# A change to a kernel

A Trainium2 kernel in raw Bass. Each change is traced through the code before it is run; then its result is given, and at the end why.

## The inputs

From the reference program:

~~~python
kernel_name = 'mk_decoder_postln_d1_seqx_r8_4dee4f'
~~~

The reference program's inputs, by name, type and shape:

~~~text
x: float32 [16, 56, 128]
ctx_768: float32 [16, 1500, 96]
L0_attn_in_proj_w: float32 [128, 288]
L0_attn_conv_w: float32 [4, 1, 288]
L0_attn_conv_b: float32 [288]
L0_attn_theta: float32 [1, 1, 32, 4, 4]
L0_attn_decay_slopes: float32 [28]
L0_attn_anchor_slopes: float32 [4]
L0_attn_score_scale: float32 [32]
L0_attn_deriv_logits: float32 [3]
L0_attn_norm_scale: float32 [32]
L0_attn_W_re: float32 [16, 4]
L0_attn_W_im: float32 [16, 4]
L0_attn_out_proj_w: float32 [128, 128]
L0_xattn_Wq: float32 [128, 128]
L0_xattn_bq: float32 [128]
L0_xattn_Wk: float32 [96, 128]
L0_xattn_bk: float32 [128]
L0_xattn_Wv: float32 [96, 128]
L0_xattn_bv: float32 [128]
L0_ffn_Wr: float32 [8, 128]
L0_ffn_br: float32 [8]
L0_ffn_W1: float32 [8, 512, 128]
L0_ffn_b1: float32 [8, 512]
L0_ffn_W2: float32 [8, 128, 512]
L0_ffn_b2: float32 [8, 128]
L0_ffn_gamma: float32 [128]
L0_ffn_beta: float32 [128]
~~~

## The kernel

This version passes the check below. Parts that the changes do not touch are left out, as marked.

~~~python
from contextlib import ExitStack
from math import log, pi, sqrt
import numpy as np
import concourse.bass as bass
from concourse import mybir
ALU = mybir.AluOpType
ACT = mybir.ActivationFunctionType
AX = mybir.AxisListType
F32 = mybir.dt.float32
F16 = mybir.dt.float16
U32 = mybir.dt.uint32
B, L, D = 16, 56, 128
K, H, M = 32, 4, 4
TAPS = 4
SK, DC = 1500, 96
E, F = 8, 512
T = B * L
HALVES = 2
HB = B // HALVES
HW = HB * L
PAIRS = B // 2
PT = 2 * L
PPH = PAIRS // HALVES
GAP = 64
GT = GAP + L
KP, KC = 125, 12
SN = 500
SB = SK // SN
FC = F // 128
HT = 128
WS = 16.0
MAGIC = 1.5 * 2.0 ** 23
LN_EPS = 1e-5
V_DOWN = 20
FIRST = [("w_in", 3 * D), ("conv_b", 3), ("theta", M), ("slope", 1), ("dist", L), ("score_scale", 1), ("deriv", 3)]
SMALL = [("norm_scale", 2 * M), ("w_ri", 2 * M * H), ("group_mask", D), ("ident", D), ("w_out", D), ("w_q", D), ("b_q", 1),
         ("w_k", DC + 1), ("w_v", D), ("w_r", E), ("b_r", E), ("gamma", D), ("beta", D), ("b_1", E * FC),
         ("b_2", D), ("iota", E)]
def places(names):
    at, n = {}, 0
    for name, width in names:
        at[name] = (n, n + width)
        n += width
    return at, n
class Own:
    def __init__(self, eng, sem):
        self.eng, self.sem, self.base, self.n = eng, sem, 0, 0
    def turn(self, base):
        self.base, self.n = base, 0
    def mark(self, ins):
        ins.then_inc(self.sem, 1)
        self.n += 1
        return self.base + self.n
    def need(self, value):
        self.eng.wait_ge(self.sem, value)
def decoder_kernel(nc, x_T, x_tok, ctx, ctx_T, first, conv_w, small, w_1, w_2, out):
    with ExitStack() as stack:
        def sb(name, shape, dt=F32):
            return stack.enter_context(nc.sbuf_tensor(name, shape, dt))
        def sem(name):
            return stack.enter_context(nc.semaphore(name))
        bank = stack.enter_context(nc.psum_tensor("bank", [128, 8, 512], F32))
# ... lines 63 to 67 left out
        def par(name, rows=128):
            a, b = at1[name] if name in at1 else at2[name]
            return (first_sb if name in at1 else small_sb)[0:rows, a:b]
# ... lines 71 to 75 left out
        reset = sb("reset", [128, M * HW])
# ... lines 77 to 84 left out
        x1 = sb("x1", [PT, PAIRS, D])
# ... lines 86 to 119 left out
        mv = sb("mv", [PT, PAIRS, 2])
        lnv = sb("lnv", [PT, PAIRS])
        rstd = sb("rstd", [PT, PAIRS])
# ... lines 123 to 131 left out
        hh = terms[:, 0:nh // 2].bitcast(F16).rearrange("p (s f j t) -> p s f j t", s=2, f=FC, j=PAIRS)
        hl = sums[:, 0:nh // 2].bitcast(F16).rearrange("p (s f j t) -> p s f j t", s=2, f=FC, j=PAIRS)
        carrier = sb("carrier", [128, 1])
        b1_now = sb("b1_now", [128, 2, FC])
        logit = sb("logit", [PT, PAIRS, E])
        top = sb("top", [PT, PAIRS, 8])
        topi = sb("topi", [PT, PAIRS, 8], U32)
        topf = sb("topf", [PT, PAIRS, 2])
        tsm = sb("tsm", [PT, 6, PAIRS])
        rw = sb("rw", [PT, PAIRS, E])
        rws = sb("rws", [PT, PAIRS, E])
        rwT = sb("rwT", [E, T])
        nmr = sb("nmr", [PT, PPH])
        acc = xtok
        s_in = sem("first_params_loaded")
        s_cw = [sem(f"conv_weights_loaded_{g}") for g in range(3)]
        s_xT = [sem(f"x_transposed_loaded_{c}") for c in range(HALVES)]
        s_par = sem("small_params_loaded")
        s_xtok = sem("x_tokens_loaded")
        s_ctx = [sem(f"ctx_loaded_{s}") for s in range(2)]
        s_ctxT = [sem(f"ctxT_loaded_{s}") for s in range(2)]
        s_w = [sem(f"expert_weights_loaded_{s}") for s in range(4)]
        s_cst = sem("constants_set")
        s_ones = sem("context_ones_set")
        s_convw = sem("conv_folded")
# ... lines 157 to 159 left out
        s_warm = sem("ones_for_warming")
# ... lines 161 to 184 left out
        own_v, own_a, own_g = sem("vector_own"), sem("scalar_own"), sem("gpsimd_own")
# ... lines 186 to 191 left out
        a_res, a_rstd, a_x2 = sem("attended_stats_ready"), sem("attend_rstd_ready"), sem("x2_ready")
        a_x2t, a_x2T, a_x2s = sem("x2_turned"), sem("x2T_ready"), sem("x2_split")
        m_wl = sem("expert_weights_split")
        m_log, m_logit, m_e = sem("logits_done"), sem("routing_dve"), sem("routing_exp")
        m_rw, m_rt, m_rwT = (sem("router_weights_ready"), sem("router_weights_turned"),
                              sem("router_weights_T_ready"))
        m_l1, m_relu, m_hl = sem("hidden_done"), sem("relu_done"), sem("hidden_split")
        m_b1, m_x2b = sem("b1_ready"), sem("x2_plus_beta_ready")
        m_l2, m_acc = sem("expert_out_done"), sem("expert_out_added")
        m_pad = sem("hidden_pads_set")
        mo_v = sem("vector_experts_own")
        f_bias = sem("final_bias_ready")
        f_var, f_rstd, f_out = sem("final_variance_ready"), sem("final_rstd_ready"), sem("final_ready")
        s_store = sem("stored")
        block = stack.enter_context(nc.Block())
        VALUE, GATE, SCORE = range(3)
        Z_ORDER = [(0, VALUE), (0, SCORE), (1, VALUE), (1, SCORE), (0, GATE), (1, GATE)]
        Z = {cg: n for n, cg in enumerate(Z_ORDER)}
        Y_BANK, SS_BANK, O_BANK, T_BANK = (6, 4), (7, 5), (3, 6), (6, 6)
        def part(e, n):
            return (n % FC, n // FC) if isinstance(e, int) and e == 0 else (n // HALVES, n % HALVES)
        C_EPS, C_HALFPI, C_FACTOR, C_ONE = range(4)
        @block.sync
        def _(sp_):
            sp_.dma_start(first_sb[:], first).then_inc(s_in, 16)
            def taps(g):
                sp_.dma_start(convw_sb[:, g].rearrange("p k n -> p (k n)"),
                              conv_w[g * TAPS * D:(g + 1) * TAPS * D].partition_broadcast(128)).then_inc(s_cw[g], 16)
            taps(VALUE)
            def tokens(c):
                sp_.dma_start(xpad[:, c * HB:(c + 1) * HB], x_T[:, c * HB:(c + 1) * HB]).then_inc(s_xT[c], 16)
            tokens(0)
            taps(SCORE)
            tokens(1)
            taps(GATE)
            sp_.dma_start(small_sb[:], small).then_inc(s_par, 16)
            sp_.dma_start(xtok[:], x_tok).then_inc(s_xtok, 16)
            def ctx_pair(i, s):
                for j in range(2):
                    sp_.dma_start(ctxT_slot[0:DC, s, j, :], ctx_T[2 * i + j]).then_inc(s_ctxT[s], 16)
            def ctx_rows(i, s):
                for j in range(2):
                    sp_.dma_start(ctx_slot[:, s, j],
                                  ctx[2 * i + j]).then_inc(s_ctx[s], 16)
            def load_w(which, e, s):
                src = (w_1, w_2)[which][e]
                sp_.dma_start(w_raw[:, s, which, :], src).then_inc(s_w[2 * which + s], 16)
            for s in range(2):
                ctx_pair(s, s)
                ctx_rows(s, s)
            for s in range(2):
                load_w(0, s, s)
                load_w(1, s, s)
            def next_ctx(i, s):
                sp_.wait_ge(a_s, i + 2)
                ctx_pair(i + 3, 1 - s)
                sp_.wait_ge(a_pv, i + 1)
                ctx_rows(i + 2, s)
            sp_.wait_ge(a_s, 1)
            ctx_pair(2, 0)
            with sp_.Fori(0, PAIRS // 2 - 2) as t:
                next_ctx(2 * t, 0)
                next_ctx(2 * t + 1, 1)
            next_ctx(PAIRS - 4, 0)
            sp_.wait_ge(a_pv, PAIRS - 2)
            ctx_rows(PAIRS - 1, 1)
            with sp_.Fori(0, E // 2 - 1) as t:
                for s in range(2):
                    for which in range(2):
                        sp_.wait_ge(m_wl, 4 * t + 2 * s + 1 + which)
                        load_w(which, 2 * t + s + 2, s)
            for half in range(HALVES):
                w = slice(half * PPH, (half + 1) * PPH)
                sp_.wait_ge(f_out, half + 1)
                sp_.dma_start(out[:, w, :], x1[:, w, :]).then_inc(s_store, 16)
            sp_.wait_ge(s_store, 16 * HALVES)
        @block.tensor
        def _(pe):
            def keep_warm(n):
                for _ in range(n):
                    mm = pe.matmul(bank[:, O_BANK[0], 0:HW // 2], reset[:, 0:D], reset[:, 0:HW // 2], start=True,
                                   stop=True)
                return mm
            pe.wait_ge(s_warm, 1)
            keep_warm(5).then_inc(s_warm, 1)
            for c, g in Z_ORDER:
                if g == VALUE:
                    pe.wait_ge(s_xT[c], 16)
                pe.wait_ge(s_convw, (VALUE, SCORE, GATE).index(g) + 1)
                for k in range(TAPS):
                    mm = pe.matmul(bank[:, Z[c, g], 0:HW], w_conv[:, g, k, :],
                                   xpad[:, HB * c:HB * (c + 1), k:k + L], start=(k == 0), stop=(k == TAPS - 1))
                mm.then_inc(s_z, 1)
            def group_sums(c, n):
                pe.wait_ge(s_blk, 1)
                pe.wait_ge(s_sum, 3 * c + 1 + n)
                if c and n == 0:
                    pe.wait_ge(s_gate, 2)
                for j in range(n * M, n * M + M):
                    mm = pe.matmul(bank[:, Y_BANK[c], 0:HW], w_blk[:, j, :], sums[:, j * HW:(j + 1) * HW],
                                   start=(j == 0), stop=(j == 2 * M - 1))
                mm.then_inc(s_y, 1)
            def group_squares(c, first, last):
                for j in range(first, last):
                    if j % M == 0:
                        pe.wait_ge(s_sq, 2 * c + 1 + j // M)
                    mm = pe.matmul(bank[:, SS_BANK[c], 0:HW], par("group_mask"), squares[:, j * HW:(j + 1) * HW],
                                   start=(j == 0), stop=(j == 2 * M - 1))
                if last == 2 * M:
                    mm.then_inc(s_ss, 1)
            def project_out(c):
                pe.wait_ge(s_yg, c + 1)
                for j in range(PPH):
                    mm = pe.matmul(bank[0:PT, O_BANK[c], j * D:(j + 1) * D], y_gated[:, c, j * PT:(j + 1) * PT],
                                   par("w_out"), start=True, stop=True)
                mm.then_inc(s_o, 1)
            def turn_x1(c):
                pe.wait_ge(s_x1, c + 1)
                for j in range(PPH):
                    mm = pe.transpose(bank[:, T_BANK[c], j * PT:(j + 1) * PT], x1[:, c * PPH + j, :],
                                      ident[0:PT, 0:PT])
                mm.then_inc(s_x1t, 1)
            group_sums(0, 0)
            group_squares(0, 0, M)
# ... lines 316 to 320 left out
            def query(i):
                pe.matmul(bank[:, 7, 0:PT], par("w_q"), x1T[:, bass.ds(i * PT, PT)],
                          start=True, stop=True).then_inc(a_q, 1)
            def query_keys(i):
                pe.wait_ge(a_qsb, i + 1)
                pe.matmul(bank[0:DC + 1, 7, 128:128 + PT], par("w_k"), q_sb[:], start=True, stop=True).then_inc(a_qk, 1)
            def scores(i, s, turn):
                pe.wait_ge(a_qksb, i + 1)
                pe.wait_ge(s_ctxT[s], turn)
                for j, rows in ((0, GAP), (1, L)):
                    for n in range(SB):
                        mm = pe.matmul(bank[j * GAP:j * GAP + rows, n, 0:SN], qk_sb[:, j * L:j * L + rows],
                                       ctxT_slot[:, s, j, n * SN:(n + 1) * SN], start=True, stop=True)
                mm.then_inc(a_s, 1)
            def turn_weights(s, third):
                for c in range(4 * third, 4 * third + 4):
                    mm = pe.transpose(bank[0:KP, 3 + third, (c % 4) * GT:(c % 4 + 1) * GT],
                                      exp_sb[s][:, c * KP:(c + 1) * KP], ident[0:GT, 0:GT])
                mm.then_inc(a_t, 1)
            def context_sum(i, s, turn):
                pe.wait_ge(a_et, 3 * i + 3)
                pe.wait_ge(s_ctx[s], turn)
                for j, rows in ((0, GAP), (1, L)):
                    for c in range(KC):
                        mm = pe.matmul(bank[j * GAP:j * GAP + rows, 6, 0:DC],
                                       expT_sb[:, c, j * GAP:j * GAP + rows], ctx_slot[:, s, j, c, :],
                                       start=(c == 0), stop=(c == KC - 1))
                mm.then_inc(a_pv, 1)
            def turn_sum(i):
                pe.wait_ge(a_u, i + 1)
                pe.transpose(bank[0:DC + 1, 7, 256:256 + GT], u_sb[:], ident[0:GT, 0:GT]).then_inc(a_ut, 1)
            def values(i):
                pe.wait_ge(a_utsb, i + 1)
                pe.matmul(bank[0:PT, 6, 128:128 + D], uT_sb[:], par("w_v", DC + 1), start=True,
                          stop=True).then_inc(a_r, 1)
            def turn_x2(i):
                pe.wait_ge(a_x2, i + 1)
                pe.transpose(bank[:, 7, 384:384 + PT], x2_now[:], ident[0:PT, 0:PT]).then_inc(a_x2t, 1)
            def attend_turn(i, s, ctxT_next, ctx_last, stage=2, more=True, last=False):
                pe.wait_ge(a_exp, i + 1)
                if not last:
# ... lines 362 to 404 left out
            attend_turn(1, 1, 64, 32, stage=1)
            with pe.Fori(1, PAIRS // 2 - 1) as t:
                attend_turn(2 * t, 0, 32 * t + 32, 32 * t)
                attend_turn(2 * t + 1, 1, 32 * t + 64, 32 * t + 32)
            attend_turn(PAIRS - 2, 0, 16 * PAIRS, 16 * PAIRS - 32, more=False)
            attend_turn(PAIRS - 1, 1, None, 16 * PAIRS, more=False, last=True)
            def hidden(e, s, n):
                f, c = part(e, n)
                for k, (w, x) in enumerate(((w1h, x2h), (w1h, x2l), (w1l, x2h))):
                    mm = pe.matmul(bank[:, n % 4, 0:HW], w[:, s, f * 128:(f + 1) * 128],
                                   x[:, c * HW:(c + 1) * HW], start=(k == 0), stop=(k == 2))
                mm.then_inc(m_l1, 1)
            def outs(e, s, n):
                half = n // 2
                if n == 0:
                    pe.wait_ge(m_wl, 2 * e + 2)
                    pe.wait_ge(m_hl, 8 * e + 8)
                if n % 2 == 0:
                    pe.wait_ge(m_acc, 2 * e + 1 + half)
                for i in (2 * n, 2 * n + 1):
                    j = i % PPH
                    for f in range(FC):
                        for k, (h_, w_) in enumerate(((hh, w2h), (hh, w2l), (hl, w2h))):
                            mm = pe.matmul(bank[:, 4 + 2 * s + half, j * D:(j + 1) * D], h_[:, s, f, i, :],
                                           w_[:, s, f, :], start=(f == 0 and k == 0), stop=(f == FC - 1 and k == 2))
                if n % 2:
                    mm.then_inc(m_l2, 1)
            def logits(i):
                return pe.matmul(bank[0:PT, 4, i * E:(i + 1) * E], x2T[:, i * PT:(i + 1) * PT], par("w_r"),
                                 start=True, stop=True)
            pe.wait_ge(m_wl, 1)
            pe.wait_ge(a_x2s, PAIRS)
            hidden(0, 0, 0)
            hidden(0, 0, 1)
            pe.wait_ge(a_vr, PAIRS - 1)
            context_sum(PAIRS - 1, 1, 16 * PAIRS)
            pe.wait_ge(a_x2T, PAIRS - 1)
            turn_x2(PAIRS - 2)
# ... lines 443 to 453 left out
            for n in range(4, 8):
                pe.wait_ge(m_relu, n - 3)
                hidden(0, 0, n)
            pe.wait_ge(m_rw, 1)
            for i in range(PAIRS):
                mm = pe.transpose(bank[0:E, 4 + i // PPH, (i % PPH) * PT:(i % PPH + 1) * PT], rw[:, i, :],
                                  ident[0:PT, 0:PT])
            mm.then_inc(m_rt, 1)
            pe.wait_ge(m_rwT, 1)
            for i in range(PAIRS):
                mm = pe.matmul(bank[0:PT, 6 + i // PPH, (i % PPH) * D:(i % PPH + 1) * D],
                               rwT[:, i * PT:(i + 1) * PT], par("b_2", E), start=True, stop=True)
            mm.then_inc(m_l2, 2)
            def expert_turn(e, s):
                pe.wait_ge(m_wl, 2 * e + 3)
                for n in range(4):
                    for k in (2 * n, 2 * n + 1):
                        pe.wait_ge(m_relu, 8 * e + k + 5)
                        hidden(e + 1, 1 - s, k)
                    outs(e, s, n)
            pe.wait_ge(m_pad, 2)
            with pe.Fori(0, E // 2 - 1) as t:
                expert_turn(2 * t, 0)
                expert_turn(2 * t + 1, 1)
            expert_turn(E - 2, 0)
            for n in range(4):
                outs(E - 1, 1, n)
        @block.scalar
        def _(act):
            own = Own(act, own_a)
            act.preload_act_table_set("natural_log_exp_and_others")
            act.wait_ge(s_sd, 1)
            nc.scalar.activation(sp[:, 1:2], sp[:, 0:1], ACT.Exp, scale=-1.0).then_inc(s_sp, 1)
            nc.scalar.activation(dsm[:, 4:7], dsm[:, 0:3], ACT.Exp).then_inc(s_sp, 1)
            act.wait_ge(s_sp, 1)
            act.wait_ge(s_cst, 1)
            nc.scalar.activation(sp[:, 2:3], sp[:, 1:2], ACT.Ln, bias=cst[:, C_ONE:C_ONE + 1]).then_inc(s_sp, 1)
            act.wait_ge(s_sd, 2)
            nc.scalar.activation(time_w[:], par("dist"), ACT.Exp, scale=sp[:, 3:4]).then_inc(s_sp, 1)
            act.wait_ge(s_in, 16)
            def read_values(c):
                act.wait_ge(s_z, Z[c, VALUE] + 1)
                nc.scalar.activation(xv[:, c, :], bank[:, Z[c, VALUE], 0:HW], ACT.Identity,
                                     bias=par("conv_b")[:, 0:1]).then_inc(s_xv, 1)
            def read_scores(c):
                act.wait_ge(s_z, Z[c, SCORE] + 1)
                act.wait_ge(s_sd, 3)
                nc.scalar.activation(sc[:, c, :], bank[:, Z[c, SCORE], 0:HW], ACT.Identity, bias=sbias[:],
                                     scale=par("score_scale")).then_inc(s_sc, 1)
            def exponentials(c):
                act.wait_ge(s_score, c + 1)
                nc.scalar.activation(sc[:, c, :], sc[:, c, :], ACT.Exp).then_inc(s_p, 1)
            def read_gates(c):
                act.wait_ge(s_z, Z[c, GATE] + 1)
                gr = own.mark(nc.scalar.activation(xg[:, c, :], bank[:, Z[c, GATE], 0:HW], ACT.Identity,
                                                   bias=par("conv_b")[:, 1:2]))
                own.need(gr)
                nc.scalar.activation(gate[:, c, :], xg[:, c, :], ACT.Tanh, scale=0.5).then_inc(s_gate, 1)
            def cosines(c):
                act.wait_ge(s_phase, c + 1)
                a = own.mark(nc.scalar.activation(pc[c], ph[c], ACT.Abs))
                own.need(a)
                nc.scalar.activation(pc[c], pc[c], ACT.Sin, scale=-1.0,
                                     bias=cst[:, C_HALFPI:C_HALFPI + 1]).then_inc(s_trig, 1)
            def sines(c):
                nc.scalar.activation(ph[c], ph[c], ACT.Sin).then_inc(s_trig, 1)
            def square(c, n):
                act.wait_ge(s_sum, 3 * c + 1 + n)
                if c:
                    act.wait_ge(s_ss, c)
                w = slice(n * M * HW, (n + 1) * M * HW)
                nc.scalar.activation(squares[:, w], sums[:, w], ACT.Square).then_inc(s_sq, 1)
            def factor(c):
                act.wait_ge(s_v, c + 1)
                a = own.mark(nc.scalar.activation(sc[:, c, :], sc[:, c, :], ACT.Ln, scale=2.0 ** -V_DOWN))
                own.need(a)
                nc.scalar.activation(sc[:, c, :], sc[:, c, :], ACT.Exp, scale=-0.5,
                                     bias=cst[:, C_FACTOR:C_FACTOR + 1]).then_inc(s_f, 1)
            def inv_std(own_, var, tmp, to, done):
                a = own_.mark(nc.scalar.activation(tmp, var, ACT.Ln, bias=cst[0:PT, C_EPS:C_EPS + 1]))
                own_.need(a)
                nc.scalar.activation(to, tmp, ACT.Exp, scale=-0.5).then_inc(done, 1)
            def mix_inv_std(c):
                w = slice(c * PPH, (c + 1) * PPH)
                act.wait_ge(s_var, c + 1)
                inv_std(own, mv[:, w, 1], lnv[:, w], rstd[:, w], s_rstd)
            def x1T_copy(c):
                act.wait_ge(s_x1t, c + 1)
                nc.scalar.copy(x1T[:, c * HW:(c + 1) * HW], bank[:, T_BANK[c], 0:HW]).then_inc(s_x1T, 1)
# ... lines 543 to 566 left out
            def queries(i):
                act.wait_ge(a_q, i + 1)
                nc.scalar.activation(q_sb[:], bank[:, 7, 0:PT], ACT.Identity, bias=qbias[:],
                                     scale=1.0 / sqrt(D)).then_inc(a_qsb, 1)
            def weights_exp(i, s):
                act.wait_ge(a_max, i + 1)
                nc.scalar.activation(exp_sb[s].rearrange("q (n k) -> q n k", n=SB), bank[0:GT, 0:SB, 0:SN], ACT.Exp,
                                     bias=neg_max[0:GT, :], accum_out=den[:, s:s + 1]).then_inc(a_exp, 1)
            def turned_sum(i):
                act.wait_ge(a_ut, i + 1)
                nc.scalar.copy(uT_sb[:].rearrange("d (j l) -> d j l", j=2),
                               bank[0:DC + 1, 7, 256:256 + 2 * GAP].rearrange("d (j l) -> d j l", j=2)[:, :, 0:L]
                               ).then_inc(a_utsb, 1)
            def attended_inv_std(i):
                act.wait_ge(a_res, i + 1)
                inv_std(loop, mv[:, 0, 1:2], lnv[:, 0:1], rstd[:, 0:1], a_rstd)
            def attend_turn(i, s, first=False, second=False, more=True, last=False):
                if second:
                    x1T_copy(1)
# ... lines 586 to 610 left out
            def relu(e, s, n):
                f, c = part(e, n)
                if n == 0:
                    act.wait_ge(m_b1, e + 1)
                act.wait_ge(m_l1, 8 * e + n + 1)
                nc.scalar.activation(hh[:, s, f, c * PPH:(c + 1) * PPH, 0:PT], bank[:, n % 4, 0:HW]
                                     .rearrange("p (j t) -> p j t", j=PPH), ACT.Relu, scale=1.0 / WS,
                                     bias=b1_now[:, s, f:f + 1])
            def relu_again(e, s, n, wait=True):
                f, c = part(e, n)
                if wait:
                    act.wait_ge(m_hl, 8 * e + n - 3)
                nc.scalar.activation(hid[:, n % 4, :], bank[:, n % 4, 0:HW], ACT.Relu, scale=1.0 / WS,
                                     bias=b1_now[:, s, f:f + 1]).then_inc(m_relu, 1)
            def b1_copy(e, s):
                a = at2["b_1"][0]
                nc.scalar.copy(b1_now[:, s, :], small_sb[:, bass.ds(a + FC * e, FC)]).then_inc(m_b1, 1)
            def first_relu(n):
                relu(0, 0, n)
                relu_again(0, 0, n, wait=n > 3)
# ... lines 631 to 639 left out
            for n in range(4, 8):
                first_relu(n)
            def expert_turn(e, s):
                b1_copy(e, s)
                for n in range(2 * FC):
                    if n == 0:
                        act.wait_ge(m_l2, 2 * e)
                    relu(e, s, n)
                    relu_again(e, s, n)
            with act.Fori(0, E // 2 - 1) as t:
                expert_turn(2 * t + 1, 1)
                expert_turn(2 * t + 2, 0)
            expert_turn(E - 1, 1)
            for k, (n, half) in enumerate(((0, 0), (1, 0), (0, 1), (1, 1))):
                w = slice(half * PPH, (half + 1) * PPH)
                act.wait_ge(f_var, k + 1)
                inv_std(own, mv[:, w, 1], lnv[:, w], rstd[:, w], f_rstd)
                if (n, half) == (0, 1):
                    act.wait_ge(f_bias, 1)
                    for j in range(PPH):
                        ins = nc.scalar.activation(x1[:, j, :], acc[:, j, :], ACT.Identity, bias=nmr[:, j:j + 1],
                                                   scale=rstd[:, j:j + 1])
                    ins.then_inc(f_out, 1)
        @block.vector
        def _(dve):
            own = Own(dve, own_v)
            V = nc.vector
            V.memset(reset[:, 0:HW], 1.0).then_inc(s_warm, 1)
            own.mark(V.memset(reset[:, HW:], 1.0))
            V.memset(u_sb[:, DC:], 1.0)
            V.memset(cst[:, C_EPS:C_EPS + 1], LN_EPS)
            V.memset(cst[:, C_HALFPI:C_HALFPI + 1], pi / 2)
            V.memset(cst[:, C_FACTOR:C_FACTOR + 1], -0.5 * V_DOWN * log(2.0) - log(2.0))
            V.memset(cst[:, C_ONE:C_ONE + 1], 1.0).then_inc(s_cst, 1)
            own.need(1)
            dve.wait_ge(s_warm, 2)
            own.mark(V.memset(reset[:].rearrange("p (n l) -> p n l", l=L)[:, :, 0:1], 0.0))
            def fold(g):
                dve.wait_ge(s_cw[g], 16)
                V.tensor_tensor(w_conv[:, g], par("w_in")[:, g * D:(g + 1) * D].unsqueeze(1)
                                .broadcast_to([128, TAPS, D]), convw_sb[:, g], ALU.mult).then_inc(s_convw, 1)
            dve.wait_ge(s_in, 16)
            fold(VALUE)
            own.mark(V.scalar_tensor_tensor(sp[:, 0:1], par("slope"), -1.0, par("slope"), ALU.mult, ALU.max))
            a = own.mark(V.tensor_reduce(dsm[:, 3:4], par("deriv"), AX.X, ALU.max))
            own.need(a)
            V.tensor_scalar(dsm[:, 0:3], par("deriv"), dsm[:, 3:4], None, ALU.subtract).then_inc(s_sd, 1)
            own.mark(V.tensor_scalar(theta_t[:], par("theta"), 1.0 / (2 * pi), None, ALU.mult))
            dve.wait_ge(s_sp, 3)
            a = own.mark(V.scalar_tensor_tensor(sp[:, 3:4], par("slope"), 0.0, sp[:, 2:3], ALU.max, ALU.add))
            own.need(a)
            V.tensor_scalar(sp[:, 3:4], sp[:, 3:4], -1.0, None, ALU.mult).then_inc(s_sd, 1)
            V.tensor_tensor(sbias[:], par("conv_b")[:, 2:3], par("score_scale"), ALU.mult).then_inc(s_sd, 1)
            a = own.mark(V.tensor_reduce(dsm[:, 7:8], dsm[:, 4:7], AX.X, ALU.add))
            own.need(a)
            a = own.mark(V.reciprocal(dsm[:, 7:8], dsm[:, 7:8]))
            own.need(a)
            a = own.mark(V.tensor_scalar(dsm[:, 8:11], dsm[:, 4:7], dsm[:, 7:8], None, ALU.mult))
            own.need(a)
            a = own.mark(V.tensor_scalar(dsm[:, 11:12], dsm[:, 10:11], -1.0, None, ALU.mult))
            fold(SCORE)
            fold(GATE)
            dve.wait_ge(s_par, 16)
            V.tensor_scalar(qbias[:], par("b_q"), 1.0 / sqrt(D), None, ALU.mult).then_inc(s_sd, 1)
            a = own.mark(V.tensor_tensor(w_rin[:], par("w_ri").rearrange("p (j h) -> p j h", j=2 * M),
                                         par("norm_scale").unsqueeze(2).broadcast_to([128, 2 * M, H]), ALU.mult))
            own.need(a)
            for j in range(2 * M):
                ins = V.tensor_tensor(w_blk[:, j, :].rearrange("p (k h) -> p k h", k=K),
                                      w_rin[:, j, :].unsqueeze(1).broadcast_to([128, K, H]),
                                      par("group_mask").rearrange("p (k h) -> p k h", k=K), ALU.mult)
            ins.then_inc(s_blk, 1)
            W = M * HW
            def clip(c):
                dve.wait_ge(s_sc, c + 1)
                V.tensor_scalar(sc[:, c, :], sc[:, c, :], 20.0, -20.0, ALU.min, ALU.max).then_inc(s_score, 1)
            def gates(c):
                dve.wait_ge(s_gate, c + 1)
                own.mark(V.scalar_tensor_tensor(gate[:, c, :], gate[:, c, :], 1.0, xg[:, c, :], ALU.add, ALU.mult))
            def weights(c):
# ... lines 720 to 729 left out
                own.need(b)
                V.scalar_tensor_tensor(q0, q0, dsm[:, 8:9], pw, ALU.add, ALU.mult).then_inc(s_poly, 1)
            def turns(c):
                dve.wait_ge(s_xv, c + 1)
# ... lines 734 to 738 left out
                own.need(a)
            def phases(c, between=None):
                for m in range(M):
                    a = own.mark(V.scalar_tensor_tensor(ph[c][:, m, :], xv[:, c, :], par("theta")[:, m:m + 1],
# ... lines 743 to 747 left out
            def cos_terms(c):
                dve.wait_ge(s_trig, 2 * c + 1)
                dve.wait_ge(s_poly, c + 1)
                a = own.mark(V.tensor_tensor(terms[:, 0:W].rearrange("p (m w) -> p m w", m=M), pc[c],
                                             poly[c].unsqueeze(1).broadcast_to([128, M, HW]), ALU.mult))
                return a
            def scan_re(c, terms_ready):
                own.need(terms_ready)
                if c:
                    dve.wait_ge(s_y, 2 * c - 1)
                    dve.wait_ge(s_sq, 2 * c - 1)
                V.tensor_tensor_scan(sums[:, 0:W], reset[:], terms[:, 0:W], 0.0, ALU.mult, ALU.add).then_inc(s_sum, 1)
                return own.mark(V.tensor_tensor_scan(sums[:, 2 * W:2 * W + HW], reset[:, 0:HW],
                                                     terms[:, 2 * W:2 * W + HW], 0.0, ALU.mult, ALU.add))
            def scan_im(c, weights_summed):
# ... lines 763 to 766 left out
                V.tensor_tensor_scan(sums[:, W:2 * W], reset[:], terms[:, W:2 * W], 0.0, ALU.mult,
                                     ALU.add).then_inc(s_sum, 2)
                own.need(weights_summed)
                a = own.mark(V.tensor_scalar(sc[:, c, :], sums[:, 2 * W:2 * W + HW], 1e-4, sqrt(LN_EPS),
                                             ALU.max, ALU.mult))
                own.need(a)
                return own.mark(V.tensor_tensor(sc[:, c, :], sc[:, c, :], sc[:, c, :], ALU.mult))
            def split(which, e, s, turn, own_):
                raw = w_raw[:, s, which, :]
                high, low = ((w1h[:, s, :], w1l[:, s, :]),
                             (w2h[:, s].rearrange("p f d -> p (f d)"), w2l[:, s].rearrange("p f d -> p (f d)")))[which]
                dve.wait_ge(s_w[2 * which + s], turn)
                a = own_.mark(V.tensor_scalar(high, raw, WS, None, ALU.mult))
                own_.need(a)
                V.scalar_tensor_tensor(low, raw, WS, high, ALU.mult, ALU.subtract).then_inc(m_wl, 1)
            def variance(c):
                dve.wait_ge(s_ss, c + 1)
                own.need(dens[c])
                V.scalar_tensor_tensor(sc[:, c, :], bank[:, SS_BANK[c], 0:HW], 1.0 / (2 * H * M), sc[:, c, :],
                                       ALU.mult, ALU.add).then_inc(s_v, 1)
            def gated(c):
                dve.wait_ge(s_f, c + 1)
                a = own.mark(V.tensor_tensor(gate[:, c, :], gate[:, c, :], sc[:, c, :], ALU.mult))
                own.need(a)
                V.tensor_tensor(y_gated[:, c, :], bank[:, Y_BANK[c], 0:HW], gate[:, c, :], ALU.mult).then_inc(s_yg, 1)
# ... lines 792 to 803 left out
            def mixed_norm(c):
                dve.wait_ge(s_rstd, c + 1)
                for j in range(c * PPH, (c + 1) * PPH):
                    ins = V.tensor_scalar(x1[:, j, :], x1[:, j, :], mv[:, j, 0:1], rstd[:, j:j + 1],
                                          ALU.subtract, ALU.mult)
                ins.then_inc(s_x1, 1)
# ... lines 810 to 832 left out
            def query_keys(i):
                dve.wait_ge(a_qk, i + 1)
                V.tensor_copy(qk_sb[:], bank[0:DC + 1, 7, 128:128 + PT]).then_inc(a_qksb, 1)
            def maximum(i):
                dve.wait_ge(a_s, i + 1)
                V.tensor_reduce(neg_max[0:GT, :], bank[0:GT, 0:SB, 0:SN], AX.XY, ALU.max,
                                negate=True).then_inc(a_max, 1)
            def x2T_copy(i):
                dve.wait_ge(a_x2t, i + 1)
                V.tensor_copy(x2T[:, bass.ds(i * PT, PT)], bank[:, 7, 384:384 + PT]).then_inc(a_x2T, 1)
            def inverse(i, s):
                dve.wait_ge(a_exp, i + 1)
                V.reciprocal(rden[:, s:s + 1], den[:, s:s + 1]).then_inc(a_rden, 1)
            def sum_copy(i, s):
                dve.wait_ge(a_rden, i + 1)
                dve.wait_ge(a_pv, i + 1)
                V.tensor_scalar(u_sb[:, 0:DC], bank[0:GT, 6, 0:DC], rden[:, s:s + 1], None, ALU.mult).then_inc(a_u, 1)
            def turned_copy(i):
                for n in (1, 2):
                    dve.wait_ge(a_t, 3 * i + n + 1)
                    V.tensor_copy(expT_sb[:, 4 * n:4 * n + 4, :], bank[0:KP, 3 + n, 0:4 * GT]
                                  .rearrange("p (c q) -> p c q", c=4)).then_inc(a_et, 1)
# ... lines 855 to 900 left out
            def hidden_low(e, s, n):
                f, c = part(e, n)
                dve.wait_ge(m_relu, 8 * e + n + 1)
                w = slice(c * PPH, (c + 1) * PPH)
                V.tensor_tensor(hl[:, s, f, w, 0:PT], hid[:, n % 4, :].rearrange("p (j t) -> p j t", j=PPH),
                                hh[:, s, f, w, 0:PT], ALU.subtract).then_inc(m_hl, 1)
            def add_outs(e, s, half):
                dve.wait_ge(m_l2, 2 * e + half + 3)
                dve.wait_ge(m_acc, 2 * e + half + 3)
                for j in range(PPH):
                    i = half * PPH + j
                    ins = V.scalar_tensor_tensor(acc[:, i, :], bank[0:PT, 4 + 2 * s + half, j * D:(j + 1) * D],
                                                 rws[:, i, bass.ds(e, 1)], acc[:, i, :], ALU.mult, ALU.add)
                ins.then_inc(m_acc, 1)
            hidden_low(0, 0, 0)
            hidden_low(0, 0, 1)
# ... lines 917 to 942 left out
            def spread(x):
                return x.unsqueeze(2).broadcast_to([PT, PAIRS, E])
# ... lines 945 to 951 left out
            own.need(a)
            V.tensor_scalar(rws[:], rw[:], 1.0 / WS, None, ALU.mult).then_inc(m_rw, 1)
            hidden_low(0, 0, 4)
            hidden_low(0, 0, 5)
# ... lines 956 to 958 left out
            hidden_low(0, 0, 7)
            dve.wait_ge(m_l2, 2)
            for half in range(HALVES):
                w = slice(half * PPH, (half + 1) * PPH)
                ins = V.tensor_tensor(acc[:, w, :], bank[0:PT, 6 + half, :].rearrange("p (j d) -> p j d", j=PPH),
                                      x2[:, w, :], ALU.add)
            ins.then_inc(m_acc, 4)
            def expert_turn(e, s, w1_turn, w2_turn):
                hidden_low(e + 1, 1 - s, 0)
                dve.wait_ge(m_l2, 2 * e + 2)
                split(1, e + 1, 1 - s, w2_turn, weight_own)
                hidden_low(e + 1, 1 - s, 1)
                hidden_low(e + 1, 1 - s, 2)
                if w1_turn is not None:
                    dve.wait_ge(m_l1, 8 * e + 8)
                    split(0, e + 2, s, w1_turn, weight_own)
                hidden_low(e + 1, 1 - s, 3)
                hidden_low(e + 1, 1 - s, 4)
                hidden_low(e + 1, 1 - s, 5)
                add_outs(e, s, 0)
                hidden_low(e + 1, 1 - s, 6)
                hidden_low(e + 1, 1 - s, 7)
                add_outs(e, s, 1)
            with dve.Fori(0, E // 2 - 1) as t:
                weight_own.turn(4 * t)
                expert_turn(2 * t, 0, 16 * t + 32, 16 * t + 16)
                expert_turn(2 * t + 1, 1, 16 * t + 32, 16 * t + 32)
            weight_own.turn(4 * (E // 2 - 1))
            expert_turn(E - 2, 0, None, 16 * (E // 2))
            def stats(half):
                for j in range(half * PPH, (half + 1) * PPH):
                    a = own.mark(V.bn_stats(stat[:, j, :], acc[:, j, :]))
                own.need(a)
                for j in range(half * PPH, (half + 1) * PPH):
                    a = V.bn_aggr(mv[:, j, :], stat[:, j, :])
                a.then_inc(f_var, 1)
            for half in range(HALVES):
                add_outs(E - 1, 1, half)
                dve.wait_ge(m_acc, 2 * E + 3 + half)
                if half:
                    dve.wait_ge(f_rstd, 2)
                    V.scalar_tensor_tensor(nmr[:], mv[:, 0:PPH, 0], -1.0, rstd[:, 0:PPH], ALU.mult,
                                           ALU.mult).then_inc(f_bias, 1)
                stats(half)
                dve.wait_ge(f_var, 2 * half + 1)
                for j in range(half * PPH, (half + 1) * PPH):
                    a = own.mark(V.scalar_tensor_tensor(acc[:, j, :], acc[:, j, :], mv[:, j, 0:1], par("gamma", PT),
                                                        ALU.subtract, ALU.mult))
                own.need(a)
                dve.wait_ge(m_x2b, 1)
                dve.wait_ge(f_rstd, 2 * half + 1)
                for j in range(half * PPH, (half + 1) * PPH):
                    a = own.mark(V.scalar_tensor_tensor(acc[:, j, :], acc[:, j, :], rstd[:, j:j + 1], x2b[:, j, :],
                                                        ALU.mult, ALU.add))
                own.need(a)
                stats(half)
            dve.wait_ge(f_rstd, 4)
            for j in range(PPH, PAIRS):
                ins = V.tensor_scalar(x1[:, j, :], acc[:, j, :], mv[:, j, 0:1], rstd[:, j:j + 1],
                                      ALU.subtract, ALU.mult)
            ins.then_inc(f_out, 1)
        @block.gpsimd
        def _(pool):
            own = Own(pool, own_g)
            G = nc.gpsimd
            G.memset(ctxT_slot[DC:DC + 1], 1.0).then_inc(s_ones, 1)
            pool.wait_ge(s_ones, 1)
            pool.wait_ge(s_cst, 1)
            pool.wait_ge(s_xv, 2)
            pool.wait_ge(s_sd, 2)
            for m in range(M):
                a = own.mark(G.tensor_scalar(ph[1][:, m, :], xv[:, 1, :], theta_t[:, m:m + 1], MAGIC,
                                             ALU.mult, ALU.add))
            own.need(a)
            G.tensor_scalar(ph[1], ph[1], -MAGIC, 2 * pi, ALU.add, ALU.mult).then_inc(s_turns, 1)
            for c in range(HALVES):
                pool.wait_ge(s_trig, 2 * c + 2)
                pool.wait_ge(s_poly, c + 1)
                if c:
                    pool.wait_ge(s_sum, 3 * c)
                W = M * HW
                ins = G.tensor_tensor(terms[:, W:2 * W].rearrange("p (m w) -> p m w", m=M), ph[c],
                                      poly[c].unsqueeze(1).broadcast_to([128, M, HW]), ALU.mult)
                ins.then_inc(s_im, 1)
            loop = Own(pool, loop_g)
            def keep(i):
                pool.wait_ge(a_x2, i + 1)
                G.tensor_copy(x2[:, bass.ds(i, 1), :].rearrange("p i d -> p (i d)"), x2_now[:]).then_inc(a_x2s, 1)
                pool.wait_ge(a_x2T, i + 2)
                xs = bass.ds(i * PT, PT)
                a = loop.mark(G.tensor_copy(x2h[:, xs], x2T[:, xs]))
                loop.need(a)
                G.tensor_tensor(x2l[:, xs], x2T[:, xs], x2h[:, xs], ALU.subtract).then_inc(a_x2s, 1)
            with pool.Fori(0, PAIRS) as i:
                loop.turn(i)
                keep(i)
            pool.wait_ge(a_x2s, 2 * PAIRS)
            G.tensor_tensor(x2b, x2, par("beta", PT).unsqueeze(1).broadcast_to([PT, PAIRS, D]),
                            ALU.add).then_inc(m_x2b, 1)
            for x in (hh, hl):
                G.memset(x.rearrange("p s f j t -> p (s f j) t")[:, :, PT:HT], 0.0).then_inc(m_pad, 1)
    return nc
def kernel(x, ctx_768, L0_attn_in_proj_w, L0_attn_conv_w, L0_attn_conv_b, L0_attn_theta, L0_attn_decay_slopes,
# ... lines 1062 to 1067 left out
    def f32(a):
        return np.asarray(a)
    def rows(a):
        return np.broadcast_to(f32(a).reshape(1, -1), (128, f32(a).size))
    def pad(a):
        a = f32(a)
        return np.concatenate([a, np.zeros((128 - a.shape[0], a.shape[1]), a.dtype)])
# ... lines 1075 to 1082 left out
    small = {
# ... lines 1084 to 1090 left out
        "norm_scale": np.tile(ns, (K, 1)),
        "w_ri": np.tile(w_ri.reshape(H, 2 * M * H), (K, 1)),
# ... lines 1093 to 1121 left out
    args = [nc.dram_tensor(name, a.shape, mybir.dt.from_np(a.dtype), kind="ExternalInput").ap()
            for name, a in arrays.items()]
    out = nc.dram_tensor("out", (PT, PAIRS, D), F32, kind="ExternalOutput").ap()
# ... lines 1125 to 1128 left out
~~~

## The check

Each version is built for the chip and then run in the instruction-level simulator with its race detector on. The run must end, and the outputs must be finite and agree with the reference within bounds. A version can fail by a data race, a semaphore race, a deadlock, NaN or inf, wrong values, a read of memory that it has not written, or a refusal by the build. The simulator fills memory that was never written with NaN and refuses most reads of bytes that still belong to an earlier tile.

## Change 1, to the kernel above

~~~diff
--- before.py
+++ after.py
@@ -141,7 +141,8 @@
         rw = sb("rw", [PT, PAIRS, E])
         rws = sb("rws", [PT, PAIRS, E])
         rwT = sb("rwT", [E, T])
-        nmr = sb("nmr", [PT, PPH])
+        nmr = sb("nmr", [PT, PAIRS])
+        rstd2 = sb("rstd2", [PT, PAIRS])
         acc = xtok
         s_in = sem("first_params_loaded")
         s_cw = [sem(f"conv_weights_loaded_{g}") for g in range(3)]
@@ -201,6 +202,8 @@
         m_pad = sem("hidden_pads_set")
         mo_v = sem("vector_experts_own")
         f_bias = sem("final_bias_ready")
+        f_last = sem("final_last_ready")
+        m_last = sem("last_expert_out_done")
         f_var, f_rstd, f_out = sem("final_variance_ready"), sem("final_rstd_ready"), sem("final_ready")
         s_store = sem("stored")
         block = stack.enter_context(nc.Block())
@@ -209,7 +212,7 @@
         Z = {cg: n for n, cg in enumerate(Z_ORDER)}
         Y_BANK, SS_BANK, O_BANK, T_BANK = (6, 4), (7, 5), (3, 6), (6, 6)
         def part(e, n):
-            return (n % FC, n // FC) if isinstance(e, int) and e == 0 else (n // HALVES, n % HALVES)
+            return (n % FC, n // FC) if isinstance(e, int) and e in (0, E - 1) else (n // HALVES, n % HALVES)
         C_EPS, C_HALFPI, C_FACTOR, C_ONE = range(4)
         @block.sync
         def _(sp_):
@@ -260,11 +263,10 @@
                     for which in range(2):
                         sp_.wait_ge(m_wl, 4 * t + 2 * s + 1 + which)
                         load_w(which, 2 * t + s + 2, s)
-            for half in range(HALVES):
-                w = slice(half * PPH, (half + 1) * PPH)
-                sp_.wait_ge(f_out, half + 1)
-                sp_.dma_start(out[:, w, :], x1[:, w, :]).then_inc(s_store, 16)
-            sp_.wait_ge(s_store, 16 * HALVES)
+            for a, b, ready, count in ((0, 4, f_out, 2), (4, 6, f_out, 3), (6, 8, f_last, 1)):
+                sp_.wait_ge(ready, count)
+                sp_.dma_start(out[:, a:b, :], x1[:, a:b, :]).then_inc(s_store, 16)
+            sp_.wait_ge(s_store, 16 * 3)
         @block.tensor
         def _(pe):
             def keep_warm(n):
@@ -273,7 +275,7 @@
                                    stop=True)
                 return mm
             pe.wait_ge(s_warm, 1)
-            keep_warm(5).then_inc(s_warm, 1)
+            keep_warm(4).then_inc(s_warm, 1)
             for c, g in Z_ORDER:
                 if g == VALUE:
                     pe.wait_ge(s_xT[c], 16)
@@ -414,10 +416,13 @@
                     mm = pe.matmul(bank[:, n % 4, 0:HW], w[:, s, f * 128:(f + 1) * 128],
                                    x[:, c * HW:(c + 1) * HW], start=(k == 0), stop=(k == 2))
                 mm.then_inc(m_l1, 1)
-            def outs(e, s, n):
+            def outs(e, s, n, last=False):
                 half = n // 2
                 if n == 0:
                     pe.wait_ge(m_wl, 2 * e + 2)
+                if last and n % 2 == 0:
+                    pe.wait_ge(m_hl, 8 * e + 4 + 4 * half)
+                elif n == 0:
                     pe.wait_ge(m_hl, 8 * e + 8)
                 if n % 2 == 0:
                     pe.wait_ge(m_acc, 2 * e + 1 + half)
@@ -427,7 +432,9 @@
                         for k, (h_, w_) in enumerate(((hh, w2h), (hh, w2l), (hl, w2h))):
                             mm = pe.matmul(bank[:, 4 + 2 * s + half, j * D:(j + 1) * D], h_[:, s, f, i, :],
                                            w_[:, s, f, :], start=(f == 0 and k == 0), stop=(f == FC - 1 and k == 2))
-                if n % 2:
+                if last:
+                    mm.then_inc(m_last, 1)
+                elif n % 2:
                     mm.then_inc(m_l2, 1)
             def logits(i):
                 return pe.matmul(bank[0:PT, 4, i * E:(i + 1) * E], x2T[:, i * PT:(i + 1) * PT], par("w_r"),
@@ -464,20 +471,32 @@
                 mm = pe.matmul(bank[0:PT, 6 + i // PPH, (i % PPH) * D:(i % PPH + 1) * D],
                                rwT[:, i * PT:(i + 1) * PT], par("b_2", E), start=True, stop=True)
             mm.then_inc(m_l2, 2)
+            def two_hidden(e, s, n):
+                for k in (2 * n, 2 * n + 1):
+                    pe.wait_ge(m_relu, 8 * e + k - 3)
+                    hidden(e, s, k)
             def expert_turn(e, s):
                 pe.wait_ge(m_wl, 2 * e + 3)
                 for n in range(4):
-                    for k in (2 * n, 2 * n + 1):
-                        pe.wait_ge(m_relu, 8 * e + k + 5)
-                        hidden(e + 1, 1 - s, k)
+                    two_hidden(e + 1, 1 - s, n)
                     outs(e, s, n)
             pe.wait_ge(m_pad, 2)
             with pe.Fori(0, E // 2 - 1) as t:
                 expert_turn(2 * t, 0)
                 expert_turn(2 * t + 1, 1)
-            expert_turn(E - 2, 0)
-            for n in range(4):
-                outs(E - 1, 1, n)
+            pe.wait_ge(m_wl, 2 * E - 1)
+            two_hidden(E - 1, 1, 0)
+            outs(E - 2, 0, 0)
+            two_hidden(E - 1, 1, 1)
+            outs(E - 2, 0, 1)
+            two_hidden(E - 1, 1, 2)
+            outs(E - 1, 1, 0, last=True)
+            two_hidden(E - 1, 1, 3)
+            outs(E - 1, 1, 1, last=True)
+            outs(E - 2, 0, 2)
+            outs(E - 2, 0, 3)
+            outs(E - 1, 1, 2, last=True)
+            outs(E - 1, 1, 3, last=True)
         @block.scalar
         def _(act):
             own = Own(act, own_a)
@@ -650,16 +669,21 @@
                 expert_turn(2 * t + 1, 1)
                 expert_turn(2 * t + 2, 0)
             expert_turn(E - 1, 1)
-            for k, (n, half) in enumerate(((0, 0), (1, 0), (0, 1), (1, 1))):
-                w = slice(half * PPH, (half + 1) * PPH)
-                act.wait_ge(f_var, k + 1)
-                inv_std(own, mv[:, w, 1], lnv[:, w], rstd[:, w], f_rstd)
-                if (n, half) == (0, 1):
-                    act.wait_ge(f_bias, 1)
-                    for j in range(PPH):
-                        ins = nc.scalar.activation(x1[:, j, :], acc[:, j, :], ACT.Identity, bias=nmr[:, j:j + 1],
-                                                   scale=rstd[:, j:j + 1])
-                    ins.then_inc(f_out, 1)
+            def final_inv_std(q, second):
+                w = slice(2 * q, 2 * q + 2)
+                act.wait_ge(f_var, 2 * q + 1 + second)
+                inv_std(own, mv[:, w, 1], lnv[:, w], rstd2[:, w] if second else rstd[:, w], f_rstd)
+            def final_norm(q):
+                act.wait_ge(f_bias, q + 1)
+                for j in (2 * q, 2 * q + 1):
+                    ins = nc.scalar.activation(x1[:, j, :], acc[:, j, :], ACT.Identity, bias=nmr[:, j:j + 1],
+                                               scale=rstd2[:, j:j + 1])
+                ins.then_inc(f_out, 1)
+            for q in range(4):
+                final_inv_std(q, False)
+                if q:
+                    final_norm(q - 1)
+                final_inv_std(q, True)
         @block.vector
         def _(dve):
             own = Own(dve, own_v)
@@ -671,9 +695,6 @@
             V.memset(cst[:, C_HALFPI:C_HALFPI + 1], pi / 2)
             V.memset(cst[:, C_FACTOR:C_FACTOR + 1], -0.5 * V_DOWN * log(2.0) - log(2.0))
             V.memset(cst[:, C_ONE:C_ONE + 1], 1.0).then_inc(s_cst, 1)
-            own.need(1)
-            dve.wait_ge(s_warm, 2)
-            own.mark(V.memset(reset[:].rearrange("p (n l) -> p n l", l=L)[:, :, 0:1], 0.0))
             def fold(g):
                 dve.wait_ge(s_cw[g], 16)
                 V.tensor_tensor(w_conv[:, g], par("w_in")[:, g * D:(g + 1) * D].unsqueeze(1)
@@ -699,6 +720,9 @@
             a = own.mark(V.tensor_scalar(dsm[:, 11:12], dsm[:, 10:11], -1.0, None, ALU.mult))
             fold(SCORE)
             fold(GATE)
+            own.need(1)
+            dve.wait_ge(s_warm, 2)
+            own.mark(V.memset(reset[:].rearrange("p (n l) -> p n l", l=L)[:, :, 0:1], 0.0))
             dve.wait_ge(s_par, 16)
             V.tensor_scalar(qbias[:], par("b_q"), 1.0 / sqrt(D), None, ALU.mult).then_inc(s_sd, 1)
             a = own.mark(V.tensor_tensor(w_rin[:], par("w_ri").rearrange("p (j h) -> p j h", j=2 * M),
@@ -983,40 +1007,68 @@
                 weight_own.turn(4 * t)
                 expert_turn(2 * t, 0, 16 * t + 32, 16 * t + 16)
                 expert_turn(2 * t + 1, 1, 16 * t + 32, 16 * t + 32)
-            weight_own.turn(4 * (E // 2 - 1))
-            expert_turn(E - 2, 0, None, 16 * (E // 2))
-            def stats(half):
-                for j in range(half * PPH, (half + 1) * PPH):
+            def stats(q):
+                for j in (2 * q, 2 * q + 1):
                     a = own.mark(V.bn_stats(stat[:, j, :], acc[:, j, :]))
                 own.need(a)
-                for j in range(half * PPH, (half + 1) * PPH):
+                for j in (2 * q, 2 * q + 1):
                     a = V.bn_aggr(mv[:, j, :], stat[:, j, :])
                 a.then_inc(f_var, 1)
-            for half in range(HALVES):
-                add_outs(E - 1, 1, half)
-                dve.wait_ge(m_acc, 2 * E + 3 + half)
-                if half:
-                    dve.wait_ge(f_rstd, 2)
-                    V.scalar_tensor_tensor(nmr[:], mv[:, 0:PPH, 0], -1.0, rstd[:, 0:PPH], ALU.mult,
-                                           ALU.mult).then_inc(f_bias, 1)
-                stats(half)
-                dve.wait_ge(f_var, 2 * half + 1)
-                for j in range(half * PPH, (half + 1) * PPH):
+            def last_outs(q):
+                dve.wait_ge(m_last, q + 1)
+                dve.wait_ge(m_acc, 2 * E + 1 + q // 2)
+                for j in (2 * q, 2 * q + 1):
+                    a = own.mark(V.scalar_tensor_tensor(acc[:, j, :], bank[0:PT, 6 + q // 2, (j % PPH) * D:
+                                                                           (j % PPH + 1) * D],
+                                                        rws[:, j, E - 1:E], acc[:, j, :], ALU.mult, ALU.add))
+                own.need(a)
+                stats(q)
+                dve.wait_ge(f_var, 2 * q + 1)
+                for j in (2 * q, 2 * q + 1):
                     a = own.mark(V.scalar_tensor_tensor(acc[:, j, :], acc[:, j, :], mv[:, j, 0:1], par("gamma", PT),
                                                         ALU.subtract, ALU.mult))
-                own.need(a)
+                return a
+            def last_sum(q, normed):
+                own.need(normed)
                 dve.wait_ge(m_x2b, 1)
-                dve.wait_ge(f_rstd, 2 * half + 1)
-                for j in range(half * PPH, (half + 1) * PPH):
+                dve.wait_ge(f_rstd, 2 * q + 1)
+                for j in (2 * q, 2 * q + 1):
                     a = own.mark(V.scalar_tensor_tensor(acc[:, j, :], acc[:, j, :], rstd[:, j:j + 1], x2b[:, j, :],
                                                         ALU.mult, ALU.add))
                 own.need(a)
-                stats(half)
-            dve.wait_ge(f_rstd, 4)
-            for j in range(PPH, PAIRS):
-                ins = V.tensor_scalar(x1[:, j, :], acc[:, j, :], mv[:, j, 0:1], rstd[:, j:j + 1],
+                stats(q)
+            def final_bias(q):
+                w = slice(2 * q, 2 * q + 2)
+                dve.wait_ge(f_rstd, 2 * q + 2)
+                V.scalar_tensor_tensor(nmr[:, w], mv[:, w, 0], -1.0, rstd2[:, w], ALU.mult, ALU.mult).then_inc(f_bias, 1)
+            weight_own.turn(4 * (E // 2 - 1))
+            hidden_low(E - 1, 1, 0)
+            dve.wait_ge(m_l2, 2 * (E - 2) + 2)
+            split(1, E - 1, 1, 16 * (E // 2), weight_own)
+            for n in range(1, 4):
+                hidden_low(E - 1, 1, n)
+            add_outs(E - 2, 0, 0)
+            hidden_low(E - 1, 1, 4)
+            hidden_low(E - 1, 1, 5)
+            a = last_outs(0)
+            hidden_low(E - 1, 1, 6)
+            hidden_low(E - 1, 1, 7)
+            last_sum(0, a)
+            a = last_outs(1)
+            final_bias(0)
+            last_sum(1, a)
+            add_outs(E - 2, 0, 1)
+            a = last_outs(2)
+            final_bias(1)
+            last_sum(2, a)
+            a = last_outs(3)
+            final_bias(2)
+            last_sum(3, a)
+            dve.wait_ge(f_rstd, 8)
+            for j in (PAIRS - 2, PAIRS - 1):
+                ins = V.tensor_scalar(x1[:, j, :], acc[:, j, :], mv[:, j, 0:1], rstd2[:, j:j + 1],
                                       ALU.subtract, ALU.mult)
-            ins.then_inc(f_out, 1)
+            ins.then_inc(f_last, 1)
         @block.gpsimd
         def _(pool):
             own = Own(pool, own_g)
~~~

### Trace

1. The hunks, in order.
   - `nmr` grows to [112, 8] and `rstd2` [112, 8] is new, 48 bytes per partition in all.
   - Semaphores `f_last` and `m_last` are added.
   - `part` uses (n % 4, n // 4) for expert 7 as well as expert 0.
   - Stores become three, over pairs 0-3, 4-5 and 6-7.
   - `keep_warm(5)` becomes 4.
   - `outs` gains `last`: a wait on `m_hl` per half and an increment of `m_last` per n.
   - `two_hidden` is factored out, and the tail of experts 6 and 7 on TensorE is interleaved (banks 0-3 hidden, 4/5 expert 6, 6/7 expert 7).
   - ScalarE's final norm goes by quarters.
   - The zeroing of `reset` moves after `fold(GATE)`.
   - VectorE's tail goes by quarters: `last_outs`, `last_sum`, `final_bias`.

2. `reset`: could a scan or a warming matmul meet the moved memset? `own.need(1)` and `wait_ge(s_warm, 2)` moved with it, so the ones and the four matmuls are done first. The next mark is `w_rin`, followed by `own.need(a)` with a higher number, which covers the memset before any scan. `s_blk` comes after that need, so TensorE work behind `group_sums` is ordered too. PE's warm-up needs only `s_warm` 1, so no cycle arises.

3. `part`: do all engines agree on expert 7? The Fori loops pass symbolic e for 1..6, and `isinstance(e, int)` fails there. `two_hidden(E - 1, 1, n)`, `act` `expert_turn(E - 1, 1)` and `hidden_low(E - 1, 1, n)` all pass the int 7. Hidden n = 0..3 is thus f = 0..3 of pairs 0-3, and n = 4..7 is pairs 4-7. The first half of the output needs only n = 0..3, and `wait_ge(m_hl, 8 * e + 4 + 4 * half)` is 60, the count after `hidden_low(7, 1, 3)`; the second half asks 64. Later writes of `hh`/`hl` go to pairs 4-7, apart from the pairs being read.

4. `two_hidden`: 8e + k - 3 with e one higher equals the old 8e + k + 5. For expert 7, k = 0 gives 53, which is the relu of expert 6's n = 4 in the same bank; k = 4 gives 57, expert 7's own n = 0. The counts are unchanged.

5. Weights: `wait_ge(m_wl, 2 * E - 1)` is 15, w1 of expert 7. `split(1, E - 1, 1, ...)` makes 16, and `outs(7, 1, 0)` asks 16. The split waits for `m_l2` 14, which is two from the bias plus two for each of experts 0-5, so slot 1 is free. `weight_own.turn(12)` precedes it.

6. Is there a deadlock in the new interleave? TensorE: h0 h1, outs(6,0), h2 h3, outs(6,1) gives `m_l2` 15, h4 h5, outs(7,0), h6 h7, outs(7,1), outs(6,2), outs(6,3) gives `m_l2` 16, outs(7,2), outs(7,3). VectorE needs `m_l2` 15 at `add_outs(6,0,0)` after it has raised `m_hl` to 60, so outs(7,0) can go. `hidden_low` 4 and 5 need relus of h4 and h5, issued before outs(7,0). `last_outs(0)` needs `m_last` 1. `hidden_low` 6 and 7 need h6 and h7, which wait only for `m_relu` 59 and 60. `m_hl` then reaches 64 for outs(7,2). `add_outs(6,0,1)` needs 16, whose matmuls need `m_acc` 14, long met. Everything advances.

7. `acc` counts: `m_acc` is 4 + 12 = 16 after expert 5, 17 after `add_outs(6,0,0)`, 18 after half 1. `last_outs` asks `2 * E + 1 + q // 2`, 17 or 18, so the sum of expert 6 has landed in that half.

8. The new PSUM reads: when is bank 6 or 7 free of TensorE? `last_outs(q)` reads `bank[0:PT, 6 + q // 2, (j % PPH) * D: ...]` after `dve.wait_ge(m_last, q + 1)`. For q = 0 that is columns 0-255 of bank 6, released by outs(7,0). outs(7,1) writes columns 256-511 of the same bank 6, on all 128 partitions, hence the same quadrants.

9. Does anything hold outs(7,1) until the q = 0 read is done? Between outs(7,0) and outs(7,1) TensorE waits only for `m_relu` 59 and 60 in `two_hidden(E - 1, 1, 3)`. Those come from `relu_again(7, 1, 2)` and (7, 1, 3), which depend on `m_hl` at most 56. `outs` with n = 1 has no wait on `m_acc`, since `n % 2 == 0` is false. In the other direction, `last_outs(0)` waits for 1, not 2. The read and the writes are therefore unordered, in one bank.

10. Is overlap also likely in time? VectorE reaches `last_outs(0)` after `hidden_low` 4 and 5, whose hidden matmuls precede outs(7,0); both waits close around the time outs(7,0) ends. TensorE then has six hidden matmuls and 24 output matmuls into bank 6, while VectorE makes two reads. Disjoint columns do not help: the Trainium skill's PSUM page says a TensorE write and a VectorE read on one bank and quadrant collide whatever the address, raising an error and returning wrong data, and that guarding must go by bank.

11. Was this so before? The old `outs` incremented `m_l2` only at `n % 2`, when the bank was complete, and `add_outs` waited for that. The printed tail's `pe.wait_ge(a_vr, PAIRS - 1)` before writing other columns of bank 6 fits the same bank-level care. The per-quarter `m_last` removes that protection. For q = 2 the same pattern recurs: `m_last` 3 permits a read of bank 7 while outs(7,3) may still write its other half. For q = 1 and q = 3 the bank is complete.

12. The statistics chain: `f_var` 2q+1, `f_rstd` 2q+1, then 2q+2 for the second norm. `final_bias(q)` waits 2q+2, and `final_norm(q)` waits `f_bias` q+1. ScalarE's q = 1 run needs `f_bias` 1, which VectorE raises before `last_sum(1)`. `rstd` is read before its neighbour `rstd2` is written; `lnv` is rewritten only after `f_var` 2q+2, which follows `f_rstd` 2q+1. `mv` is rewritten by the second `stats` only after `f_rstd` 2q+1. `nmr` and `rstd2` are written before use.

13. The stores: `f_out` 2 means pairs 0-3, 3 means 4-5, and `f_last` 1 follows `f_rstd` 8 and pairs 6-7. The wait for 48 is the full count of all three. This closes.

14. Weighing: counts, deadlock, values and initialisation close. What remains is the bank 6 read at `last_outs(0)` against the writes of outs(7,1), unordered on the printed lines, and the bank 7 repeat. The forecast is a data race in the form of a PSUM bank conflict; the doubt is whether the detector tests by bank or only by bytes, since the columns are disjoint.

Verdict before the run: it fails with a data race (chance of passing: 30 in 100).

### Result

The version failed with a data race.

~~~text
PsumBankConflict: PSUM bank conflict (core 0): DVE READ(bank) and the earlier PE WRITE(bank) both use PSUM bank 6, partitions 0-31, and nothing orders them: the earlier instruction is PE instruction #1334 and engine DVE is only synchronized with PE instructions through #1313.
Prior Instruction I-1217 :  PE Matmult out=[dt.float32@bank_set+3456:[[4096, 128], [1, 128]]] in=[dt.float16@w2h_set+512:[[1024, 128], [1, 128]], dt.float16@sums_set+4480:[[8192, 128], [1, 128]]] start_tensor_calc=False stop_tensor_calc=False tile_size=(128, 128) tile_position=(0, 0) 
Current Instruction I-2502 : DVE TensorScalarPtr wait:S[expert_out_added]>=17 out=[dt.float32@xtok_set:[[1024, 112], [1, 128]]] in=[dt.float32@bank_set+3072:[[4096, 112], [1, 128]], dt.float32@rws_set+7:[[64, 112], [1, 1]], dt.float32@xtok_set:[[1024, 112], [1, 128]]] op0=AluOpType.mult reverse0=False op1=AluOpType.add reverse1=False apply_transpose=False is_tensor_scalar_addr=False is_scalar_tensor_tensor=True is_tensor_tensor_scan=False negate_second_output=False  update:S[vector_own]++1
~~~

## Trying a fix

Steps 8 to 10 found it. In bank 6, the PE write at `bank_set+3456` is column 384, pair 3, from `outs(E - 1, 1, 1, last=True)`; the DVE read at 3072 is pair 0 in `last_outs(0)`. PE is known only through #1313, the `m_last` 1 increment, and #1334 follows it. Step 11's bank 7 repeat needs the same wait.

~~~diff
--- before.py
+++ after.py
@@ -1016,5 +1016,5 @@
                 a.then_inc(f_var, 1)
             def last_outs(q):
-                dve.wait_ge(m_last, q + 1)
+                dve.wait_ge(m_last, 2 * (q // 2) + 2)
                 dve.wait_ge(m_acc, 2 * E + 1 + q // 2)
                 for j in (2 * q, 2 * q + 1):
~~~

The waits become 2, 2, 4, 4, so both quarters in a bank are read after its last matmul. The new risk is a cycle: `outs` n = 1 follows hidden 6 and 7, which need `m_relu` 59 and 60, and those need `m_hl` at most 56, already raised. For bank 7, `m_hl` 64 and `m_acc` 16 are met before `last_outs(2)`. Quarters, counts and stores stay; a fault further down the tail, hidden so far, is the remaining doubt. Chance of passing: 88 in 100.

The patched version passed the check.

The run confirms that waits of 2, 2, 4, 4 on `m_last` leave no fault that the check finds; the patched version was not run on a chip. The patch cures the fault and orders nothing in quarters 1 and 3 beyond the change. It gives up the overlap of `last_outs(0)` with outs(7,1), and of `last_outs(2)` with outs(7,3). The bank 7 wait was not tested alone. No other printed place needs it.

## Why change 1 failed

The deciding rule comes from the message and the Trainium skill's PSUM page: a TensorE write and a VectorE read on one bank and quadrant collide even on disjoint columns. By that page a run on a chip in which the two overlap would raise an error, and the read would mostly return wrong data (not run).

Before the change, `outs` raised `m_l2` only at `n % 2`, when the whole bank, which holds one half of the pairs, was complete.

The trace in hindsight. The forecast was right, and steps 8 and 9 decided it. The result settles step 14's doubt: the check works by bank, since the columns are disjoint. Step 11's remark on `a_vr` rested partly on left-out lines, but the verdict did not need it. Its second fault, `last_outs(2)` on bank 7 against outs(7,3), is not named by the message and was not shown by a run of its own; the patched version orders that pair too, by waiting for `m_last` 4.

To carry over. When a completion signal is split so that a reader may start on part of a PSUM bank, check that no later TensorE write goes to the same bank and quadrant unordered with that read; disjoint columns do not protect it.
